# Global-attention scores: both heads of a pair in one scoring unit, with the GT layout, the PG ring and the unit schedule adjusted

A Trainium2 kernel in raw Bass, reviewed for correctness before it was run.

## The reference

~~~python
import numpy as np
import jax
import jax.numpy as jnp
def _softmax(x, axis=-1):
    return jax.nn.softmax(x, axis=axis)
def _gelu(x):
    return jax.nn.gelu(x, approximate=True)
def _silu(x):
    return jax.nn.silu(x)
def _sigmoid(x):
    return jax.nn.sigmoid(x)
def _layernorm(x, axis=-1, eps=1e-05):
    m = jnp.mean(x, axis=axis, keepdims=True)
    v = jnp.var(x, axis=axis, keepdims=True)
    return (x - m) / jnp.sqrt(v + eps)
def _scatter_add(tgt, idx, src, axis=0):
    return tgt.at[idx].add(src)
def _segment_sum(src, seg, n):
    return jax.ops.segment_sum(src, seg, n)
kernel_name = 'mk_sandwich_d1_jaxref_r4_44d4f3'
def setup_inputs(seed: int=0):
    np.random.seed(seed)
    _w = jnp.asarray
    def _L0_attn_setup():
        import jax, jax.numpy as jnp
        import numpy as np
        import math
        HIDDEN = 512
        NUM_HEADS = 16
        HEAD_DIM = HIDDEN // NUM_HEADS
        BATCH = 2
        SEQ = 1024
        BLOCK = 128
        TOPK = 64
        NEG = -1000000000.0
        def _split_heads(x):
            n, t, _ = x.shape
            return x.reshape(n, t, NUM_HEADS, HEAD_DIM).transpose(0, 2, 1, 3)
        def _local_attention(q, k, v):
            n, h, t, d = q.shape
            nb = t // BLOCK
            half = BLOCK // 2
            qb = q.reshape(n, h, nb, BLOCK, d)
            win = jnp.arange(nb)[:, None] * BLOCK - half + jnp.arange(2 * BLOCK)[None, :]
            valid = (win >= 0) & (win < t)
            winc = jnp.clip(win, 0, t - 1)
            kb = k[:, :, winc, :]
            vb = v[:, :, winc, :]
            scores = jnp.einsum('nhbqd,nhbkd->nhbqk', qb, kb) / math.sqrt(d)
            scores = jnp.where(valid[None, None, :, None, :], scores, NEG)
            probs = jax.nn.softmax(scores, axis=-1)
            ctx = jnp.einsum('nhbqk,nhbkd->nhbqd', probs, vb)
            return ctx.reshape(n, h, t, d)
        def _global_index(q):
            n, h, t, d = q.shape
            norm = jnp.linalg.norm(q, axis=-1)
            _, top_idx = jax.lax.top_k(norm, TOPK - 2)
            bos = jnp.zeros((n, h, 1), jnp.int32)
            eos = jnp.full((n, h, 1), t - 1, jnp.int32)
            return jnp.concatenate([bos, top_idx.astype(jnp.int32), eos], axis=-1)
        key = jax.random.key(seed)
        ks = jax.random.split(key, 7)
        s = 1.0 / math.sqrt(HIDDEN)
        return {'hidden_states': jax.random.normal(ks[0], (BATCH, SEQ, HIDDEN), jnp.float32), 'Wq': jax.random.normal(ks[1], (HIDDEN, HIDDEN), jnp.float32) * s, 'bq': jnp.zeros((HIDDEN,), jnp.float32), 'Wk': jax.random.normal(ks[2], (HIDDEN, HIDDEN), jnp.float32) * s, 'bk': jnp.zeros((HIDDEN,), jnp.float32), 'Wv': jax.random.normal(ks[3], (HIDDEN, HIDDEN), jnp.float32) * s, 'bv': jnp.zeros((HIDDEN,), jnp.float32)}
    _L0_attn_in = _L0_attn_setup()
    def _L0_ffn_setup():
        import jax, jax.numpy as jnp
        import numpy as np
        B, S, D = (4, 512, 512)
        E = 8
        H = 704
        CAP_F = 1.0
        def _moe(x, Wg, W1, W3, W2, sw1, sw3, sw2):
            b, sl, d = x.shape
            T = b * sl
            C = int(CAP_F * T / E)
            xt = x.reshape(T, d)
            probs = jax.nn.softmax(xt @ Wg, axis=-1)
            eidx = jnp.argmax(probs, axis=-1)
            gate = jnp.take_along_axis(probs, eidx[:, None], 1)[:, 0]
            oh = jax.nn.one_hot(eidx, E, dtype=jnp.int32)
            pos = (jnp.cumsum(oh, axis=0) * oh).sum(-1) - 1
            keep = pos < C
            flat = jnp.where(keep, eidx * C + pos, E * C)
            xd = jnp.zeros((E * C, d), x.dtype).at[flat].set(xt, mode='drop')
            xd = xd.reshape(E, C, d)
            h = jax.nn.silu(jnp.einsum('ecd,edh->ech', xd, W1)) * jnp.einsum('ecd,edh->ech', xd, W3)
            oe = jnp.einsum('ech,ehd->ecd', h, W2).reshape(E * C, d)
            out = jnp.take(oe, jnp.minimum(flat, E * C - 1), axis=0)
            out = out * (gate * keep.astype(x.dtype))[:, None]
            shared = jax.nn.silu(xt @ sw1) * (xt @ sw3) @ sw2
            return (out + shared).reshape(b, sl, d)
        key = jax.random.key(seed)
        ks = jax.random.split(key, 8)
        s = lambda fan: 1.0 / np.sqrt(fan)
        return {'x': jax.random.normal(ks[0], (B, S, D), jnp.float32), 'Wg': jax.random.normal(ks[1], (D, E), jnp.float32) * s(D), 'W1': jax.random.normal(ks[2], (E, D, H), jnp.float32) * s(D), 'W3': jax.random.normal(ks[3], (E, D, H), jnp.float32) * s(D), 'W2': jax.random.normal(ks[4], (E, H, D), jnp.float32) * s(H), 'sw1': jax.random.normal(ks[5], (D, H), jnp.float32) * s(D), 'sw3': jax.random.normal(ks[6], (D, H), jnp.float32) * s(D), 'sw2': jax.random.normal(ks[7], (H, D), jnp.float32) * s(H)}
    _L0_ffn_in = _L0_ffn_setup()
    _d = {'L0_attn_hidden_states': _L0_attn_in['hidden_states'], 'L0_attn_Wq': _L0_attn_in['Wq'], 'L0_attn_bq': _L0_attn_in['bq'], 'L0_attn_Wk': _L0_attn_in['Wk'], 'L0_attn_bk': _L0_attn_in['bk'], 'L0_attn_Wv': _L0_attn_in['Wv'], 'L0_attn_bv': _L0_attn_in['bv'], 'L0_ffn_Wg': _L0_ffn_in['Wg'], 'L0_ffn_W1': _L0_ffn_in['W1'], 'L0_ffn_W3': _L0_ffn_in['W3'], 'L0_ffn_W2': _L0_ffn_in['W2'], 'L0_ffn_sw1': _L0_ffn_in['sw1'], 'L0_ffn_sw3': _L0_ffn_in['sw3'], 'L0_ffn_sw2': _L0_ffn_in['sw2']}
    _x0 = _d['L0_attn_hidden_states']
    _d['L0_attn_hidden_states'] = jax.random.normal(jax.random.fold_in(jax.random.key(seed), 1), (2, 1024, 512), dtype=_x0.dtype)
    del _x0
    return _d
def reference(L0_attn_hidden_states, L0_attn_Wq, L0_attn_bq, L0_attn_Wk, L0_attn_bk, L0_attn_Wv, L0_attn_bv, L0_ffn_Wg, L0_ffn_W1, L0_ffn_W3, L0_ffn_W2, L0_ffn_sw1, L0_ffn_sw3, L0_ffn_sw2):
    def _L0_attn_ref(hidden_states, Wq, bq, Wk, bk, Wv, bv):
        import jax, jax.numpy as jnp
        import numpy as np
        import math
        HIDDEN = 512
        NUM_HEADS = 16
        HEAD_DIM = HIDDEN // NUM_HEADS
        BATCH = 2
        SEQ = 1024
        BLOCK = 128
        TOPK = 64
        NEG = -1000000000.0
        def _split_heads(x):
            n, t, _ = x.shape
            return x.reshape(n, t, NUM_HEADS, HEAD_DIM).transpose(0, 2, 1, 3)
        def _local_attention(q, k, v):
            n, h, t, d = q.shape
            nb = t // BLOCK
            half = BLOCK // 2
            qb = q.reshape(n, h, nb, BLOCK, d)
            win = jnp.arange(nb)[:, None] * BLOCK - half + jnp.arange(2 * BLOCK)[None, :]
            valid = (win >= 0) & (win < t)
            winc = jnp.clip(win, 0, t - 1)
            kb = k[:, :, winc, :]
            vb = v[:, :, winc, :]
            scores = jnp.einsum('nhbqd,nhbkd->nhbqk', qb, kb) / math.sqrt(d)
            scores = jnp.where(valid[None, None, :, None, :], scores, NEG)
            probs = jax.nn.softmax(scores, axis=-1)
            ctx = jnp.einsum('nhbqk,nhbkd->nhbqd', probs, vb)
            return ctx.reshape(n, h, t, d)
        def _global_index(q):
            n, h, t, d = q.shape
            norm = jnp.linalg.norm(q, axis=-1)
            _, top_idx = jax.lax.top_k(norm, TOPK - 2)
            bos = jnp.zeros((n, h, 1), jnp.int32)
            eos = jnp.full((n, h, 1), t - 1, jnp.int32)
            return jnp.concatenate([bos, top_idx.astype(jnp.int32), eos], axis=-1)
        q = _split_heads(hidden_states @ Wq + bq)
        k = _split_heads(hidden_states @ Wk + bk)
        v = _split_heads(hidden_states @ Wv + bv)
        n, h, t, d = q.shape
        ctx = _local_attention(q, k, v)
        idx = _global_index(q)
        qg = jnp.take_along_axis(q, idx[..., None], axis=-2)
        g_scores = jnp.einsum('nhqd,nhkd->nhqk', qg, k) / math.sqrt(d)
        g_probs = jax.nn.softmax(g_scores, axis=-1)
        g_ctx = jnp.einsum('nhqk,nhkd->nhqd', g_probs, v)
        bn = jnp.arange(n)[:, None, None]
        bh = jnp.arange(h)[None, :, None]
        ctx = ctx.at[bn, bh, idx].set(g_ctx)
        out = ctx.transpose(0, 2, 1, 3).reshape(n, t, h * d)
        return out
    def _L0_ffn_ref(x, Wg, W1, W3, W2, sw1, sw3, sw2):
        import jax, jax.numpy as jnp
        import numpy as np
        B, S, D = (4, 512, 512)
        E = 8
        H = 704
        CAP_F = 1.0
        def _moe(x, Wg, W1, W3, W2, sw1, sw3, sw2):
            b, sl, d = x.shape
            T = b * sl
            C = int(CAP_F * T / E)
            xt = x.reshape(T, d)
            probs = jax.nn.softmax(xt @ Wg, axis=-1)
            eidx = jnp.argmax(probs, axis=-1)
            gate = jnp.take_along_axis(probs, eidx[:, None], 1)[:, 0]
            oh = jax.nn.one_hot(eidx, E, dtype=jnp.int32)
            pos = (jnp.cumsum(oh, axis=0) * oh).sum(-1) - 1
            keep = pos < C
            flat = jnp.where(keep, eidx * C + pos, E * C)
            xd = jnp.zeros((E * C, d), x.dtype).at[flat].set(xt, mode='drop')
            xd = xd.reshape(E, C, d)
            h = jax.nn.silu(jnp.einsum('ecd,edh->ech', xd, W1)) * jnp.einsum('ecd,edh->ech', xd, W3)
            oe = jnp.einsum('ech,ehd->ecd', h, W2).reshape(E * C, d)
            out = jnp.take(oe, jnp.minimum(flat, E * C - 1), axis=0)
            out = out * (gate * keep.astype(x.dtype))[:, None]
            shared = jax.nn.silu(xt @ sw1) * (xt @ sw3) @ sw2
            return (out + shared).reshape(b, sl, d)
        return _moe(x, Wg, W1, W3, W2, sw1, sw3, sw2)
    x = L0_attn_hidden_states
    x = x + _layernorm(_L0_attn_ref(_layernorm(x, axis=-1), L0_attn_Wq, L0_attn_bq, L0_attn_Wk, L0_attn_bk, L0_attn_Wv, L0_attn_bv), axis=-1)
    x = x + _layernorm(_L0_ffn_ref(_layernorm(x, axis=-1), L0_ffn_Wg, L0_ffn_W1, L0_ffn_W3, L0_ffn_W2, L0_ffn_sw1, L0_ffn_sw3, L0_ffn_sw2), axis=-1)
    return x
_drawn_inputs = setup_inputs
def setup_inputs(seed=0):
    import zlib
    import numpy as np
    out = dict(_drawn_inputs(seed))
    spreads = {'L0_attn_bq': (0.0, 0.1), 'L0_attn_bk': (0.0, 0.1), 'L0_attn_bv': (0.0, 0.1)}
    factors = {}
    for name, (base, spread) in spreads.items():
        noise = np.random.default_rng([zlib.crc32(name.encode()), seed]).standard_normal(out[name].shape)
        drawn = base * np.exp(spread * noise) if base else spread * noise
        out[name] = jnp.asarray(drawn.astype(out[name].dtype))
    for name, factor in factors.items():
        out[name] = (out[name] * factor).astype(out[name].dtype)
    return out
~~~

## The kernel before

This version passed the check below.

Parts that the change does not touch are left out, as marked.

~~~python
from contextlib import ExitStack
import concourse.bass as bass
from concourse import mybir
ALU = mybir.AluOpType
ACT = mybir.ActivationFunctionType
AXX = mybir.AxisListType.X
F32 = mybir.dt.float32
F32R = mybir.dt.float32r
BF16 = mybir.dt.bfloat16
U32 = mybir.dt.uint32
P = 128
T = 2048
SEQ = 1024
D = 512
HEADS = 16
HD = 32
NB = 8
E = 8
H = 704
CAP = 256
TOP = 62
EPS = 1e-5
SCALE = HD ** -0.5
FAR = 4096.0
FAR_ROW = 1048576.0
class Mark:
    def __init__(self, sem, count):
        self.sem, self.count = sem, count
class Slot:
    def __init__(self, sem):
        self.sem, self.count = sem, 0
    def next(self):
        self.count += 16
        return Mark(self.sem, self.count)
class Ring:
    def __init__(self, bufs, slots=None, first=()):
        self.bufs, self.n = bufs, -1
        self.busy = [list(first) for _ in bufs]
# ... lines 39 to 44 left out
class Queues:
    def __init__(self, sems):
        self.q = {e: [] for e in ("pe", "dve", "act", "pool", "sp")}
        self.sem = sems
        self.count = {e: 0 for e in sems}
    def do(self, e, fn, after=(), mark=True):
        inc = None
        out = None
# ... lines 53 to 76 left out
def sandwich(nc, x, wq, bq, wk, bk, wv, bv, wg, w1, w3, w2, s1, s3, s2, out):
    xf = x.rearrange("b t d -> (b t) d")
    outf = out.rearrange("b t d -> (b t) d")
    qd = nc.dram_tensor("scr_q", (2, D, T), F32, kind="Internal").ap()
    kd = nc.dram_tensor("scr_k", (2, D, T), F32, kind="Internal").ap()
    vd = nc.dram_tensor("scr_v", (T, 2 * D), F32, kind="Internal").ap()
    qtok = nc.dram_tensor("scr_qtok", (T, D), F32, kind="Internal").ap()
    ctxd = nc.dram_tensor("scr_ctx", (T, D), F32, kind="Internal").ap()
    x1d = nc.dram_tensor("scr_x1", (T, D), F32, kind="Internal").ap()
    shd = nc.dram_tensor("scr_sh", (T, D), F32, kind="Internal").ap()
    xdd = nc.dram_tensor("scr_xd", (E * CAP, D), F32, kind="Internal").ap()
    h2d = nc.dram_tensor("scr_h2", (T // 2, D), F32, kind="Internal").ap()
    oed = nc.dram_tensor("scr_oe", (E * CAP, D), F32, kind="Internal").ap()
    qrows = qtok.rearrange("t (h d) -> (t h) d", d=HD)
    crows = ctxd.rearrange("t (h d) -> (t h) d", d=HD)
    with ExitStack() as top:
        sems = {e: top.enter_context(nc.semaphore(f"s_{e}")) for e in ("pe", "dve", "act", "pool")}
        Q = Queues(sems)
        do, dma = Q.do, Q.dma
        names = iter(range(1000))
        def slot():
            return Slot(top.enter_context(nc.semaphore(f"d{next(names)}")))
        def sb(stack, name, shape, dt=F32):
            return stack.enter_context(nc.sbuf_tensor(name, shape, dt))
        banks = [top.enter_context(nc.psum_tensor(f"bank{i}", [P, 512], F32)) for i in range(6)]
        wide = top.enter_context(nc.psum_tensor("wide", [P, 1024], F32))
        def f(ap):
            return ap.bitcast(F32)
        def copy(e, dst, src, after):
            if e == "act":
                return do(e, lambda g: g.activation(dst, src, ACT.Copy), after)
            return do(e, lambda g: g.tensor_copy(dst, src), after)
        def tt(dst, a, b, op, after, e="dve"):
            return do(e, lambda g: g.tensor_tensor(dst, a, b, op), after)
        def ts(dst, a, s1_, s2_, op0, op1, after, e="dve"):
            if op1 is None:
                return do(e, lambda g: g.tensor_scalar(dst, a, s1_, None, op0), after)
            return do(e, lambda g: g.tensor_scalar(dst, a, s1_, s2_, op0, op1), after)
        def act(dst, src, fn, after, **kw):
            return do("act", lambda g: g.activation(dst, src, fn, **kw), after)
        def red(dst, src, op, after):
            return do("dve", lambda g: g.tensor_reduce(dst, src, AXX, op), after)
        def mm(ps, a, b, start, stop, after=(), mark=False):
            return do("pe", lambda g: g.matmul(ps, a, b, start=start, stop=stop, skip_group_check=True),
                      after, mark=mark)
        def tr(ps, a, idn, after=(), mark=False):
            return do("pe", lambda g: g.transpose(ps, a, idn), after, mark=mark)
        def split(hi, lo, src, e_hi, after):
# ... lines 125 to 136 left out
        FG = sb(top, "FG", [P, 16], U32)
        GK = sb(top, "GK", [P, 16])
        GC = sb(top, "GC", [P, 16, HD])
        ISC = sb(top, "ISC", [P, 2, 8], U32)
        rb = sb(top, "R13", [P, 4, 2 * H])
        r2 = sb(top, "R2", [P, 6, D])
        CXB = [sb(top, f"CX{i}", [P, D]) for i in range(3)]
        XXB = [sb(top, f"XX{i}", [P, D]) for i in range(5)]
        STC = Ring([sb(top, f"STC{i}", [P, 16]) for i in range(4)])
# ... lines 146 to 150 left out
        IG = sb(early, "IG", [P, 2, 8], U32)
        G = sb(early, "G", [P, 16, HD])
# ... lines 153 to 177 left out
        NRM = [sb(early, f"NRM{b}", [16, SEQ]) for b in range(2)]
        TV = [sb(early, f"TV{b}", [16, 64]) for b in range(2)]
        TI = [sb(early, f"TI{b}", [16, 64], U32) for b in range(2)]
        IDF = [sb(early, f"IDF{b}", [16, 64]) for b in range(2)]
        FD = [sb(early, f"FD{b}", [16, 2, 64]) for b in range(2)]
        FS = [sb(early, f"FS{b}", [16, 2, 64]) for b in range(2)]
        EQ = [sb(early, f"EQ{b}", [16, 2, 64]) for b in range(2)]
        RC = sb(early, "RC", [16, 2])
# ... lines 186 to 198 left out
        def norm_scale(src, st, after):
# ... lines 200 to 202 left out
            return do("pool", lambda g: g.tensor_tensor(st[:, 2:3], st[:, 3:4], mhalf[:, :], ALU.pow), [a, m_half])
        def product3(ps, lh, ll, rh, rl, start, stop, after=(), mark=False):
            mm(ps, lh, rh, start, False, after)
            mm(ps, lh, rl, False, False)
# ... lines 207 to 232 left out
        QS = Ring(QS0, [slot() for _ in QS0])
        KS = Ring(KS0, [slot() for _ in KS0])
        VS = Ring(VS0, [slot() for _ in VS0])
# ... lines 236 to 246 left out
        def load_head(n, after=()):
# ... lines 248 to 258 left out
            heads[n] = dict(qi=qi, q=qb, ki=ki, k=kb, mq=mq, mk=mk)
        def load_v(m, after=()):
            b, q4 = divmod(m, 4)
            vi, vb, vfree = VS.take()
# ... lines 263 to 277 left out
        with ExitStack() as st:
            xr = Ring([r2[:, i, :] for i in range(4)], [slot() for _ in range(4)])
            zt = r2[:, 4, :]
            WH = sb(st, "WH", [P, 4, 3 * D], F32R)
            WL = sb(st, "WL", [P, 4, 3 * D], F32R)
# ... lines 283 to 285 left out
            HT = Ring([sb(st, f"HT{i}", [P, 2, 4, 512], F32R) for i in range(2)])
# ... lines 287 to 467 left out
            def topk_round(b, r):
                N_, V_, I_ = NRM[b], TV[b], TI[b]
# ... lines 470 to 477 left out
            def topk_step(u):
# ... lines 479 to 484 left out
                if u in (41, 44):
                    topk_round(1, (u - 41) // 3)
            def topk_rows(b, tb, tfree):
                F_, D_, S_f, E_ = IDF[b], FD[b], FS[b], EQ[b]
                a = copy("dve", F_[:, :], TI[b][:, :], [tk[b]["m"]])
# ... lines 490 to 499 left out
                tr(tb[:, 0:16], D_[:, :, :].rearrange("p a b -> p (a b)"), ident[0:16, 0:16], [af] + tfree)
                m_t = tr(tb[:, 16:32], S_f[:, :, :].rearrange("p a b -> p (a b)"), ident[0:16, 0:16], [s_], mark=True)
                for o, dst in ((0, IG), (16, ISC)):
                    v = tb[:, o:o + 16].rearrange("p (g s) -> p g s", s=2)
                    for s in range(2):
                        m = copy("dve", dst[64 * s:64 * s + 64, b, :], v[64 * s:64 * s + 64, :, s], [m_t])
                m_ig[b] = m
                return m
# ... lines 508 to 517 left out
            m_zero = stores[0]
            fence_ps = [do("pe", lambda g: g.matmul(ps_n[:, 0:2], ident[:, :], ident[:, 0:2], start=True, stop=True),
                           [m_nrm[-1]]), Q_last(Q, "dve"), Q_last(Q, "act")]
            fence = fence_ps + [m_ig[0], m_zero]
            fence += qkstore[-4:] + qtstore[-2:] + vstore[-4:]
        CX = Ring(CXB, [slot() for _ in CXB], first=fence)
        XX = Ring(XXB, [slot() for _ in XXB], first=fence)
# ... lines 525 to 536 left out
        def h_mean(t):
            if t + 2 < 16 and t != 3:
                load_tile(t + 2)
            ci, cb, mc, xi, xb, mx_ = loads[t]
            si, sb_, sf = STC.take()
            hs[t] = dict(si=si, sb=sb_, m_r=norm_scale(cb[:, :], sb_, [mc] + sf))
        def h_x1(t):
            ci, cb, mc, xi, xb, mx_ = loads[t]
            d = hs[t]
            sb_ = d["sb"]
            m_n = ts(cb[:, :], cb[:, :], sb_[:, 0:1], sb_[:, 2:3], ALU.subtract, ALU.mult, [d["m_r"]])
            m_x1 = tt(xb[:, :], xb[:, :], cb[:, :], ALU.add, [m_n, mx_], e="pool")
            CX.busy[ci].append(m_x1)
            m_s = dma("sp", x1_slots[t % 4], lambda g: g.dma_start(x1d[t * P:(t + 1) * P, :], xb[:, :]),
                      [m_x1] + ([x1_marks[t - 4]] if t >= 4 else []))
            x1_marks.append(m_s)
            XX.busy[xi].append(m_s)
            d["m_x1"] = m_x1
        def h_mean2(t):
            d = hs[t]
            d["m_r"] = norm_scale(loads[t][4][:, :], d["sb"], [d["m_x1"]])
        with ExitStack() as st:
            def ring(name, n, shape, dt=F32, slots=False, first=fence_ps):
                return Ring([sb(st, f"{name}{i}", shape, dt) for i in range(n)],
                            [slot() for _ in range(n)] if slots else None, first=first)
            for r, shape in ((QS, [96, SEQ]), (KS, [96, SEQ]), (VS, [P, 9, 2, 192])):
                for i in range(len(r.bufs), 2 if r is VS else 4):
                    r.bufs.append(sb(st, f"late{next(names)}", shape, F32R))
                    r.busy.append(list(fence))
                    r.slots.append(slot())
            PT = ring("PT", 4, [P, 2, 6, P], F32R)
            PTG = ring("PTG", 3, [P, 2, 512], F32R)
            PP = ring("PP", 4, [P, 2, 256])
            ST = ring("ST", 6, [P, 4, 2, 2])
            OS = ring("OS", 2, [P, 256])
            OT = ring("OT", 2, [P, 4, HD])
            PG = ring("PG", 2, [P, SEQ], first=fence)
            SG = ring("SG", 2, [P, 4], first=fence)
            GS = sb(st, "GS", [P, 8, 96], F32R)
            GT = sb(st, "GT", [96, 16, P], F32R)
            CT = ring("CT", 8, [P, 2, P], slots=True, first=fence)
            S_ = Ring(banks[0:2], first=fence_ps)
            T_ = Ring(banks[2:4], first=fence_ps)
            O_ = Ring(banks[4:6], first=fence_ps)
            W_ = Ring([wide], first=fence_ps)
            begun = fence
            for b in PT.bufs:
                m_z = do("pool", lambda g, b=b: g.memset(f(b[:, :, 1, :]), 0.0), fence_ps)
                m_z = do("pool", lambda g, b=b: g.memset(f(b[:, :, 4, :]), 0.0), fence_ps)
            for b in VS.bufs:
                m_z = do("pool", lambda g, b=b: g.memset(f(b[:, :, :, 0:64]), 0.0), begun)
            m_zpt = m_z
            def stack_q(b):
                r = slice(8 * b, 8 * b + 8)
                a1 = copy("dve", GS[:, :, 32:64], G[:, r, :], gm[8 * b + 4:8 * b + 8] + begun + gs_busy)
                a2 = copy("dve", GS[:, :, 64:96], G[:, r, :], [])
                a3 = tt(GS[:, :, 0:32], G[:, r, :], f(GS[:, :, 32:64]), ALU.subtract, [a1])
                wi, wb, wfree = W_.take()
                for k in range(8):
                    m_t = tr(wb[0:96, k * P:(k + 1) * P], f(GS[:, k, :]), ident[:, :],
                             [a2, a3] + wfree + begun, mark=(k == 7))
                gs_busy[:] = [m_t]
                m_gt[b] = copy("act", GT[:, r, :], wb[0:96, :].rearrange("p (r t) -> p r t", r=8), [m_t])
                W_.busy[wi].append(m_gt[b])
            gs_busy = []
            ct, ctx_stored, gp = {}, {}, {}
            pairs = {}
            def no(self):
                pass
            class Local:
                def __init__(self, i, p, s):
                    self.i, self.p, self.s = i, p, s
                    self.n = 2 * i + s
                def scores(self):
                    n, p, s = self.n, self.p, self.s
                    hd = heads[n]
                    self.si, sbk, sfree = S_.take()
                    if s == 0:
                        sti, stb, stfree = ST.take()
                        pairs[self.i, p] = dict(sti=sti, st=stb, stfree=stfree)
                    self.g = pairs[self.i, p]
                    stb, stfree = self.g["st"], self.g["stfree"]
                    for a in range(2):
                        i = 2 * p + a
                        lo, hi = max(0, 128 * i - 64), min(SEQ, 128 * i + 192)
                        c0 = a * 256 + (64 if i == 0 else 0)
                        m_s = mm(sbk[:, c0:c0 + hi - lo], hd["q"][:, i * P:(i + 1) * P], hd["k"][:, lo:hi],
                                 True, True, [hd["mq"], hd["mk"]] + sfree, mark=(a == 1))
                    self.v = sbk[:, :].rearrange("p (a c) -> p a c", a=2)
                    self.rng = [(64, 256) if p == 0 and a == 0 else (0, 192) if p == 3 and a == 1 else (0, 256)
                                for a in range(2)]
                    if p in (0, 3):
                        for a in range(2):
                            l, r = self.rng[a]
                            m_x = red(stb[:, 0, a, s:s + 1], self.v[:, a, l:r], ALU.max, [m_s] + stfree)
                    else:
                        m_x = red(stb[:, 0, :, s], self.v, ALU.max, [m_s] + stfree)
                    self.m_b = ts(stb[:, 1, :, s], stb[:, 0, :, s], -SCALE, None, ALU.mult, None, [m_x])
                    if p == 3:
                        QS.busy[hd["qi"]].append(m_s)
                        KS.busy[hd["ki"]].append(m_s)
                def exps(self):
                    stb = self.g["st"]
                    s = self.s
                    self.pi, self.P, pfree = PP.take()
                    for a in range(2):
                        l, r = self.rng[a]
                        self.m_e = act(self.P[:, a, l:r], self.v[:, a, l:r], ACT.Exp, [self.m_b] + pfree,
                                       bias=stb[:, 1, a, s:s + 1], scale=SCALE, accum_out=stb[:, 2, a, s:s + 1])
                    S_.busy[self.si].append(self.m_e)
                def turn(self):
                    p = self.p
                    self.ti, tb, tfree = T_.take()
                    self.pti, self.pt, ptfree = PT.take()
                    self.rows = []
                    for a in range(2):
                        for half in range(2):
                            l = half * 128
                            r = l + 128
                            if p == 0 and a == 0 and half == 0:
                                l = 64
                            if p == 3 and a == 1 and half == 1:
                                r = 192
                            k = 2 * a + half
                            self.rows.append(r - l)
                            m_t = tr(tb[0:r - l, k * P:(k + 1) * P], self.P[:, a, l:r], ident[:, :],
                                     [self.m_e] + tfree, mark=(k == 3))
                    PP.busy[self.pi].append(m_t)
                    if p == 0:
# ... lines 666 to 689 left out
                def values(self):
                    n, p, s, g_ = self.n, self.p, self.s, self.g
                    V = vq[n // 4]
                    j = n % 4
                    if s == 0:
                        g_["oi"], g_["o"], g_["ofree"] = O_.take()
                    ob = g_["o"]
                    for t in (1, 0, 2):
                        rows = self.rows[(0, 1, 3)[t]]
                        for l in range(2):
                            first = t == 1 and l == 0
                            c0 = 128 * s
                            c1 = c0 + 128 - 64 * s - 32 * l
                            w = V["v"][0:rows, 2 * p + t, j // 2, c0:c1]
                            m_o = mm(ob[0:c1 - c0, 0:256], w,
                                     self.pt[0:rows, l, 2 * t:2 * t + 2, :], first and s == 0,
                                     s == 1 and t == 2 and l == 1,
                                     self.m_pt + [V["m"], m_zpt] + g_["ofree"], mark=(t == 2 and l == 1))
                    PT.busy[self.pti].append(m_o)
                    if s == 0:
                        return
                    self.oi, self.os, fr = OS.take()
                    self.m_c = copy("act", self.os[:, :], ob[:, 0:256], [m_o] + fr)
                def finish(self):
                    if self.s == 0:
                        return
                    i, p, g_ = self.i, self.p, self.g
                    stb, ob = g_["st"], g_["o"]
                    for a in range(2):
                        m_t = tr(ob[:, 256 + a * P:256 + (a + 1) * P], self.os[:, a * P:(a + 1) * P], swap[:, :],
                                 [self.m_c, m_swap], mark=(a == 1))
                    OS.busy[self.oi].append(m_t)
                    m_r = do("dve", lambda g: g.reciprocal(stb[:, 3, :, :], stb[:, 2, :, :]), [self.m_e])
                    oi, ot, otfree = OT.take()
                    m_a = red(ot[:, :, :], ob[:, 256:512].rearrange("p (k v d) -> p k d v", v=2, d=HD), ALU.add,
                              [m_t] + otfree)
                    O_.busy[g_["oi"]].append(m_a)
                    b, i8 = divmod(i, 8)
                    if i % 2 == 0:
                        ct[p] = CT.take()
                    ci, cb, cfree = ct[p]
                    c0 = 64 * (i % 2)
                    m_f = tt(cb[:, :, c0:c0 + 64].rearrange("p a (s d) -> p a s d", s=2),
                             ot[:, :, :].rearrange("p (a s) d -> p a s d", a=2),
                             stb[:, 3, :, :].unsqueeze(3).broadcast_to([P, 2, 2, HD]), ALU.mult,
                             [m_a, m_r] + cfree, e="pool")
                    OT.busy[oi].append(m_f)
                    ST.busy[g_["sti"]].append(m_f)
                    if i % 2 == 1:
                        r0 = b * SEQ + 256 * p
                        h0 = (i8 // 2) * P
                        m = dma("sp", CT.slots[ci], lambda g: g.dma_start(
                            ctxd[r0:r0 + 256, h0:h0 + P].rearrange("(a p) c -> p a c", p=P), cb[:, :, :]), [m_f])
                        CT.busy[ci].append(m)
                        ctx_stored.setdefault(i // 2, []).append(m)
            def turn_hi(parts, after):
                for src, hi, lo in parts:
                    a = copy("act", hi, src, after)
                return a
            def turn_lo(parts, m_hi):
                for src, hi, lo in parts:
                    b = tt(lo, src, f(hi), ALU.subtract, [m_hi])
                return b
            class GlobalScores:
                def __init__(self, i, s):
                    self.i, self.s = i, s
                def scores(self):
                    i, s = self.i, self.s
                    hd = heads[2 * i + s]
                    self.wi, wb, wfree = W_.take()
                    self.wb = wb
                    rows = slice(64 * s, 64 * s + 64)
                    if s == 0:
                        pgi, pg, pgfree = PG.take()
                        sgi, sg, sgfree = SG.take()
                        gp[i] = dict(pgi=pgi, pg=pg, free=pgfree + sgfree, sgi=sgi, sg=sg)
                    g_ = gp[i]
                    for c in range(2):
                        m_s = mm(wb[:, c * 512:(c + 1) * 512], GT[:, i, :], hd["k"][:, c * 512:(c + 1) * 512],
                                 True, True, [hd["mk"], m_gt[i // 8]] + wfree, mark=(c == 1))
                    KS.busy[hd["ki"]].append(m_s)
                    sg = g_["sg"]
                    m_x = red(sg[rows, 0:1], wb[rows, :], ALU.max, [m_s] + g_["free"])
                    self.m_b = ts(sg[rows, 1:2], sg[rows, 0:1], -SCALE, None, ALU.mult, None, [m_x])
                def exps(self):
                    g_ = gp[self.i]
                    sg = g_["sg"]
                    rows = slice(64 * self.s, 64 * self.s + 64)
                    m = act(g_["pg"][rows, :], self.wb[rows, :], ACT.Exp, [self.m_b] + g_["free"],
                            bias=sg[rows, 1:2], scale=SCALE, accum_out=sg[rows, 2:3])
                    g_["m_e", self.s] = m
                    W_.busy[self.wi].append(m)
                turn = rest = values = finish = no
            class GlobalValues:
                def __init__(self, i, r):
                    self.i, self.r = i, r
                    self.tiles = [[0, 1, 2, 3], [4, 5, 6, 7], [8]][r]
                scores = exps = no
                def turn(self):
                    g_ = gp[self.i]
                    self.ti, tb, tfree = T_.take()
                    self.pti, self.pt, ptfree = PTG.take()
                    for k, t in enumerate(self.tiles):
                        lo, hi = max(0, 128 * t - 64), min(SEQ, 128 * t + 64)
                        m_t = tr(tb[0:hi - lo, k * P:(k + 1) * P], g_["pg"][:, lo:hi], ident[:, :],
                                 [g_["m_e", 0], g_["m_e", 1]] + tfree, mark=(t == self.tiles[-1]))
                    self.parts = [(tb[0:rows, l:r], self.pt[0:rows, 0, l:r], self.pt[0:rows, 1, l:r])
                                  for rows, l, r in ([(64, 0, 128), (128, 128, 512)], [(128, 0, 512)],
                                                     [(64, 0, 128)])[self.r]]
                    if self.r == 2:
                        PG.busy[g_["pgi"]].append(m_t)
                    self.m_hi = turn_hi(self.parts, [m_t] + ptfree)
                rest = Local.rest
                def values(self):
                    i, r = self.i, self.r
                    g_ = gp[i]
                    V = vq[i // 2]
                    ofree = []
                    if r == 0:
                        g_["wi"], g_["w"], ofree = W_.take()
                    w = g_["w"]
                    for k, t in enumerate(self.tiles):
                        rows = 64 if t in (0, 8) else 128
                        m_o = mm(w[:, 0:256].rearrange("p (l q) -> p l q", l=2), V["v"][0:rows, t, i % 2, 64:192],
                                 self.pt[0:rows, :, k * P:(k + 1) * P], t == 0, t == 8,
                                 self.m_pt + [V["m"]] + ofree, mark=(k == len(self.tiles) - 1))
                    PTG.busy[self.pti].append(m_o)
                    if r < 2:
                        return
                    if i % 2 == 1:
                        VS.busy[V["i"]].append(m_o)
                    self.oi, self.os, fr = OS.take()
                    os = self.os
                    m_c = copy("act", os[:, 0:128], w[:, 128:256], [m_o] + fr)
                    self.m_a = tt(os[:, 128:256], w[:, 0:128], os[:, 0:128], ALU.add, [m_c])
                def finish(self):
                    if self.r < 2:
                        return
                    i = self.i
                    g_ = gp[i]
                    w, sg = g_["w"], g_["sg"]
                    m_t = tr(w[:, 512:640], self.os[:, 128:256], ident[:, :], [self.m_a], mark=True)
                    OS.busy[self.oi].append(m_t)
                    m_r = do("dve", lambda g: g.reciprocal(sg[:, 3:4], sg[:, 2:3]), [g_["m_e", 0], g_["m_e", 1]])
                    for s in range(2):
                        rw = slice(64 * s, 64 * s + 64)
                        m_a = red(GC[rw, i, :], w[rw, 512 + 64 * s:576 + 64 * s].rearrange("p (v d) -> p d v", v=2),
                                  ALU.add, [m_t])
                    W_.busy[g_["wi"]].append(m_a)
                    m_f = ts(GC[:, i, :], GC[:, i, :], sg[:, 3:4], None, ALU.mult, None, [m_a, m_r])
                    SG.busy[g_["sgi"]].append(m_f)
                    g_["m_f"] = m_f
                    if i % 2 == 1 and i > 1:
                        scatter_rows(i // 2 - 1)
            sc_slots = [slot() for _ in range(2)]
            sc = []
            def scatter_rows(m):
                for i in (2 * m, 2 * m + 1):
                    b, g = divmod(i, 8)
                    sc.append(dma("pool", sc_slots[i % 2], lambda e, b=b, g=g, i=i: e.indirect_dma_start(
                        out=crows, out_offset=bass.IndirectOffsetOnAxis(ap=ISC[:, b, g:g + 1], axis=0),
                        in_=GC[:, i, :], in_offset=None,
                        bounds_check=T * HEADS - 1, oob_is_err=False),
                        ctx_stored[m] + [gp[i]["m_f"], m_ig[b]] + ([sc[i - 2]] if i >= 2 else [])))
                if m % 4 == 3:
                    ctx_ready[m // 4] = sc[-2:]
            units, hook = [], {}
            for i in range(16):
                hook[len(units)] = i
                local = [Local(i, p, s) for p in range(4) for s in range(2)]
                wide_ = [GlobalScores(i, 0), GlobalScores(i, 1)] + [GlobalValues(i, r) for r in range(3)]
                units += local[0:5] + [wide_[0], local[5], wide_[1], wide_[2], wide_[3], local[6], wide_[4], local[7]]
            U = len(units)
            def rows_1():
                wi, wb, wfree = W_.take()
                W_.busy[wi].append(topk_rows(1, wb, wfree))
                gather_q(1, begun)
            chores = {4: lambda: stack_q(0), 30: rows_1, 56: lambda: stack_q(1)}
            for b in busy13 + busy2:
                b += begun
            for u in range(U + 7):
                if u == 156:
                    load_tile(0)
                    load_tile(1)
                if u < U:
                    if u in hook:
                        i = hook[u]
                        if i < 15:
                            load_head(2 * i + 2)
                            load_head(2 * i + 3)
                    if u % 13 == 10 and 30 < u < 110:
                        n = u // 13 - 2
                        (load_13 if n < 3 else load_2)(0, n % 3)
                    if u % 13 == 6 and (u // 13) % 2 == 0 and u // 26 + 1 < 8:
                        load_v(u // 26 + 1)
                    units[u].scores()
                if u % 4 == 2 and 6 <= u < 30:
                    topk_round(1, 2 + (u - 6) // 4)
                if 0 <= u - 5 < U:
                    units[u - 5].values()
                if 0 <= u - 6 < U:
                    units[u - 6].finish()
                if 0 <= u - 1 < U:
                    units[u - 1].exps()
                if 0 <= u - 2 < U:
                    units[u - 2].turn()
                if 0 <= u - 3 < U:
                    units[u - 3].rest()
                if u >= 160 and u % 4 == 0 and (u - 160) // 4 < 12:
                    t, what = divmod((u - 160) // 4, 3)
                    (h_mean, h_x1, h_mean2)[what](t)
                if u in chores:
                    chores[u]()
            scatter_rows(7)
            fence = [gp[15]["m_f"], Q_last(Q, "pe"), Q_last(Q, "act"), Q_last(Q, "dve"), Q_last(Q, "pool")]
            fence_ct = ctx_stored[7]
        early.close()
        with ExitStack() as st:
            XT = Ring([sb(st, f"XT{i}", [P, 2, 4, 512], F32R) for i in range(2)])
            XL = Ring([sb(st, f"XL{i}", [P, 4, P]) for i in range(2)])
            H2 = sb(st, "H2", [P, 7, D])
            CUM = sb(st, "CUM", [P, 17, E])
            W13H = sb(st, "W13H", [P, 4, 2 * H], F32R)
            W13L = sb(st, "W13L", [P, 4, 2 * H], F32R)
            W2H = sb(st, "W2H", [P, 6, D], F32R)
            W2L = sb(st, "W2L", [P, 6, D], F32R)
            HH = sb(st, "HH", [P, 2, 6, 512], F32R)
            h2s = [slot() for _ in range(2)]
            SIL = Ring([sb(st, f"SIL{i}", [P, 512]) for i in range(2)], first=fence_ct)
            OUTR = Ring([sb(st, f"OUTR{i}", [P, D]) for i in range(2)], [slot() for _ in range(2)],
                        first=fence_ct)
            LG = sb(st, "LG", [P, 10, 4, E])
            LS = sb(st, "LS", [P, 12, 4])
            XP = sb(st, "XP", [P, 16, E])
            XS = sb(st, "XS", [P, 2, 16])
            CUMB = sb(st, "CUMB", [P, 4, E], BF16)
            OHB = sb(st, "OHB", [P, 4, E], BF16)
            FSI = sb(st, "FSI", [P, 16], U32)
            UP = Ring(banks[0:4])
            DN = Ring([wide[:, 0:512], wide[:, 512:1024]])
            TPC = Ring([banks[4]])
            MSC = Ring([banks[5]])
            begun = fence
            free13 = [[] for _ in range(11)]
            free2 = [[] for _ in range(6)]
            w13 = [[] for _ in range(11)]
            w2m = [[] for _ in range(6)]
            def split_13(j, c, e_hi):
                s = slice(c * P, (c + 1) * P)
                g = (c if c < 6 else c - 6) // 2
                w13[c] = split(W13H[:, :, s], W13L[:, :, s], rb[:, :, s], e_hi, [m13[j, g]] + free13[c] + begun)
                busy13[g] += w13[c]
            def split_2(j, m, e_hi):
                r = slice(0, P) if m < 5 else slice(64, P)
                w2m[m] = split(W2H[r, m, :], W2L[r, m, :], r2[r, m, :], e_hi, [m2[j, m // 2]] + free2[m] + begun + fence_ct)
                busy2[m // 2] += w2m[m]
            hfree = [[] for _ in range(6)]
            def up(XTb, x0, xready, N, step):
                ready = []
                for m in range(6):
                    pa_i, pa, f1 = UP.take()
                    if m < 5:
                        pb_i, pb, f2 = UP.take()
                        tiles = ((pa, m, f1), (pb, 6 + m, f2))
                        busy = (pa_i, pb_i)
                    else:
                        tiles = ((pa, 5, f1),)
                        busy = (pa_i,)
                    for ps, c, fr in tiles:
                        s = slice(c * P, (c + 1) * P)
                        for k in range(4):
                            m_p = product3(ps[:, 0:N], W13H[:, k, s], W13L[:, k, s], XTb[:, 0, k, x0:x0 + N],
                                           XTb[:, 1, k, x0:x0 + N], k == 0, k == 3, fr + w13[c] + xready,
                                           mark=(k == 3))
                        free13[c] = [m_p]
                    if m < 5:
                        a_in, b_in, r = pa[:, 0:N], pb[:, 0:N], slice(0, P)
                    else:
                        a_in, b_in, r = pa[0:64, 0:N], pa[64:P, 0:N], slice(64, P)
                    si, sl, sf = SIL.take()
                    m_s = act(sl[r, 0:N], a_in, ACT.Silu, [m_p] + sf)
                    m_h = tt(sl[r, 0:N], b_in, sl[r, 0:N], ALU.mult, [m_s])
                    for q in busy:
                        UP.busy[q].append(m_h)
# ... lines 974 to 977 left out
                return m_p, ready
            def down(tiles, hready, take):
                for t0 in range(0, tiles, 2):
                    got = [DN.take() for _ in range(2)]
# ... lines 982 to 1006 left out
            scat, h2_marks = [], []
            def turned(src, dst, col, after, free, ring=None):
                ring = ring or TPC
                ti, tb, tf = ring.take()
# ... lines 1011 to 1080 left out
            def route_count(g4):
# ... lines 1082 to 1088 left out
                L = LG[:, 1, :, :]
# ... lines 1090 to 1228 left out
            for q, (job, g) in enumerate(passes):
                d_ = xt[q]
                N = 256 if 1 <= job <= 8 else 512
# ... lines 1232 to 1320 left out
_INS = ['L0_attn_hidden_states', 'L0_attn_Wq', 'L0_attn_bq', 'L0_attn_Wk', 'L0_attn_bk', 'L0_attn_Wv', 'L0_attn_bv',
        'L0_ffn_Wg', 'L0_ffn_W1', 'L0_ffn_W3', 'L0_ffn_W2', 'L0_ffn_sw1', 'L0_ffn_sw3', 'L0_ffn_sw2']
_OUTS = [((2, 1024, 512), 'float32')]
def kernel(**inputs):
# ... lines 1325 to 1330 left out
    for name in _INS:
        a = _np.ascontiguousarray(inputs[name])
        arrays[f"in_{name}_dram"] = a
        args.append(nc.dram_tensor(f"in_{name}_dram", a.shape, _mybir.dt.from_np(a.dtype), kind="ExternalInput").ap())
    for i, (shape, dtype) in enumerate(_OUTS):
        dt = _mybir.dt.from_np(_np.dtype(dtype))
        args.append(nc.dram_tensor(f"out_{i}_dram", shape, dt, kind="ExternalOutput").ap())
# ... lines 1338 to 1342 left out
~~~

## The change

The global-query scores of a head pair used to be computed by two units, each running all 128 query columns against one head's keys and using only half the output rows. The change stores the stationary operand as head 0's 64 columns, 64 zero columns, then head 1's 64 columns. Two accumulating matmuls per PSUM bank then put both heads' scores on their own partition halves, and one max, one scale and one Exp cover all 128 rows. Each pair now takes 12 units instead of 13, so the chores, weight loads, value loads and early tile work are re-timed, and PG drops to one buffer to pay for the wider GT.

~~~diff
--- before.py
+++ after.py
@@ -569,12 +569,12 @@
             PP = ring("PP", 4, [P, 2, 256])
             ST = ring("ST", 6, [P, 4, 2, 2])
             OS = ring("OS", 2, [P, 256])
             OT = ring("OT", 2, [P, 4, HD])
-            PG = ring("PG", 2, [P, SEQ], first=fence)
+            PG = ring("PG", 1, [P, SEQ], first=fence)
             SG = ring("SG", 2, [P, 4], first=fence)
             GS = sb(st, "GS", [P, 8, 96], F32R)
-            GT = sb(st, "GT", [96, 16, P], F32R)
+            GT = sb(st, "GT", [96, 16, 192], F32R)
             CT = ring("CT", 8, [P, 2, P], slots=True, first=fence)
             S_ = Ring(banks[0:2], first=fence_ps)
             T_ = Ring(banks[2:4], first=fence_ps)
             O_ = Ring(banks[4:6], first=fence_ps)
@@ -585,8 +585,9 @@
                 m_z = do("pool", lambda g, b=b: g.memset(f(b[:, :, 4, :]), 0.0), fence_ps)
             for b in VS.bufs:
                 m_z = do("pool", lambda g, b=b: g.memset(f(b[:, :, :, 0:64]), 0.0), begun)
             m_zpt = m_z
+            m_zgt = do("pool", lambda g: g.memset(f(GT[:, :, 64:128]), 0.0), fence)
             def stack_q(b):
                 r = slice(8 * b, 8 * b + 8)
                 a1 = copy("dve", GS[:, :, 32:64], G[:, r, :], gm[8 * b + 4:8 * b + 8] + begun + gs_busy)
                 a2 = copy("dve", GS[:, :, 64:96], G[:, r, :], [])
@@ -595,9 +596,10 @@
                 for k in range(8):
                     m_t = tr(wb[0:96, k * P:(k + 1) * P], f(GS[:, k, :]), ident[:, :],
                              [a2, a3] + wfree + begun, mark=(k == 7))
                 gs_busy[:] = [m_t]
-                m_gt[b] = copy("act", GT[:, r, :], wb[0:96, :].rearrange("p (r t) -> p r t", r=8), [m_t])
+                m_gt[b] = copy("act", GT[:, r, :].rearrange("p r (z t) -> p r z t", z=3)[:, :, 0:3:2, :],
+                               wb[0:96, :].rearrange("p (r z t) -> p r z t", r=8, z=2), [m_t] + begun)
                 W_.busy[wi].append(m_gt[b])
             gs_busy = []
             ct, ctx_stored, gp = {}, {}, {}
             pairs = {}
@@ -750,36 +752,33 @@
                 for src, hi, lo in parts:
                     b = tt(lo, src, f(hi), ALU.subtract, [m_hi])
                 return b
             class GlobalScores:
-                def __init__(self, i, s):
-                    self.i, self.s = i, s
+                def __init__(self, i):
+                    self.i = i
                 def scores(self):
-                    i, s = self.i, self.s
-                    hd = heads[2 * i + s]
+                    i = self.i
                     self.wi, wb, wfree = W_.take()
                     self.wb = wb
-                    rows = slice(64 * s, 64 * s + 64)
-                    if s == 0:
-                        pgi, pg, pgfree = PG.take()
-                        sgi, sg, sgfree = SG.take()
-                        gp[i] = dict(pgi=pgi, pg=pg, free=pgfree + sgfree, sgi=sgi, sg=sg)
-                    g_ = gp[i]
+                    pgi, pg, pgfree = PG.take()
+                    sgi, sg, sgfree = SG.take()
+                    gp[i] = dict(pgi=pgi, pg=pg, free=pgfree + sgfree, sgi=sgi, sg=sg)
                     for c in range(2):
-                        m_s = mm(wb[:, c * 512:(c + 1) * 512], GT[:, i, :], hd["k"][:, c * 512:(c + 1) * 512],
-                                 True, True, [hd["mk"], m_gt[i // 8]] + wfree, mark=(c == 1))
-                    KS.busy[hd["ki"]].append(m_s)
-                    sg = g_["sg"]
-                    m_x = red(sg[rows, 0:1], wb[rows, :], ALU.max, [m_s] + g_["free"])
-                    self.m_b = ts(sg[rows, 1:2], sg[rows, 0:1], -SCALE, None, ALU.mult, None, [m_x])
+                        for s in range(2):
+                            hd = heads[2 * i + s]
+                            m_s = mm(wb[:, c * 512:(c + 1) * 512], GT[:, i, 64 * s:64 * s + 128],
+                                     hd["k"][:, c * 512:(c + 1) * 512], s == 0, s == 1,
+                                     [hd["mk"], m_gt[i // 8], m_zgt] + wfree, mark=(c == 1))
+                            if c == 1:
+                                KS.busy[hd["ki"]].append(m_s)
+                    m_x = red(sg[:, 0:1], wb[:, :], ALU.max, [m_s] + gp[i]["free"])
+                    self.m_b = ts(sg[:, 1:2], sg[:, 0:1], -SCALE, None, ALU.mult, None, [m_x])
                 def exps(self):
                     g_ = gp[self.i]
                     sg = g_["sg"]
-                    rows = slice(64 * self.s, 64 * self.s + 64)
-                    m = act(g_["pg"][rows, :], self.wb[rows, :], ACT.Exp, [self.m_b] + g_["free"],
-                            bias=sg[rows, 1:2], scale=SCALE, accum_out=sg[rows, 2:3])
-                    g_["m_e", self.s] = m
-                    W_.busy[self.wi].append(m)
+                    g_["m_e"] = act(g_["pg"][:, :], self.wb[:, :], ACT.Exp, [self.m_b] + g_["free"],
+                                    bias=sg[:, 1:2], scale=SCALE, accum_out=sg[:, 2:3])
+                    W_.busy[self.wi].append(g_["m_e"])
                 turn = rest = values = finish = no
             class GlobalValues:
                 def __init__(self, i, r):
                     self.i, self.r = i, r
@@ -791,9 +790,9 @@
                     self.pti, self.pt, ptfree = PTG.take()
                     for k, t in enumerate(self.tiles):
                         lo, hi = max(0, 128 * t - 64), min(SEQ, 128 * t + 64)
                         m_t = tr(tb[0:hi - lo, k * P:(k + 1) * P], g_["pg"][:, lo:hi], ident[:, :],
-                                 [g_["m_e", 0], g_["m_e", 1]] + tfree, mark=(t == self.tiles[-1]))
+                                 [g_["m_e"]] + tfree, mark=(t == self.tiles[-1]))
                     self.parts = [(tb[0:rows, l:r], self.pt[0:rows, 0, l:r], self.pt[0:rows, 1, l:r])
                                   for rows, l, r in ([(64, 0, 128), (128, 128, 512)], [(128, 0, 512)],
                                                      [(64, 0, 128)])[self.r]]
                     if self.r == 2:
@@ -829,9 +828,9 @@
                     g_ = gp[i]
                     w, sg = g_["w"], g_["sg"]
                     m_t = tr(w[:, 512:640], self.os[:, 128:256], ident[:, :], [self.m_a], mark=True)
                     OS.busy[self.oi].append(m_t)
-                    m_r = do("dve", lambda g: g.reciprocal(sg[:, 3:4], sg[:, 2:3]), [g_["m_e", 0], g_["m_e", 1]])
+                    m_r = do("dve", lambda g: g.reciprocal(sg[:, 3:4], sg[:, 2:3]), [g_["m_e"]])
                     for s in range(2):
                         rw = slice(64 * s, 64 * s + 64)
                         m_a = red(GC[rw, i, :], w[rw, 512 + 64 * s:576 + 64 * s].rearrange("p (v d) -> p d v", v=2),
                                   ALU.add, [m_t])
@@ -856,33 +855,33 @@
             units, hook = [], {}
             for i in range(16):
                 hook[len(units)] = i
                 local = [Local(i, p, s) for p in range(4) for s in range(2)]
-                wide_ = [GlobalScores(i, 0), GlobalScores(i, 1)] + [GlobalValues(i, r) for r in range(3)]
-                units += local[0:5] + [wide_[0], local[5], wide_[1], wide_[2], wide_[3], local[6], wide_[4], local[7]]
+                wide_ = [GlobalScores(i)] + [GlobalValues(i, r) for r in range(3)]
+                units += local[0:5] + [wide_[0], local[5], wide_[1], wide_[2], local[6], wide_[3], local[7]]
             U = len(units)
             def rows_1():
                 wi, wb, wfree = W_.take()
                 W_.busy[wi].append(topk_rows(1, wb, wfree))
                 gather_q(1, begun)
-            chores = {4: lambda: stack_q(0), 30: rows_1, 56: lambda: stack_q(1)}
+            chores = {4: lambda: stack_q(0), 28: rows_1, 52: lambda: stack_q(1)}
             for b in busy13 + busy2:
                 b += begun
             for u in range(U + 7):
-                if u == 156:
+                if u == 136:
                     load_tile(0)
                     load_tile(1)
                 if u < U:
                     if u in hook:
                         i = hook[u]
                         if i < 15:
                             load_head(2 * i + 2)
                             load_head(2 * i + 3)
-                    if u % 13 == 10 and 30 < u < 110:
-                        n = u // 13 - 2
+                    if u % 12 == 10 and 30 < u < 100:
+                        n = u // 12 - 2
                         (load_13 if n < 3 else load_2)(0, n % 3)
-                    if u % 13 == 6 and (u // 13) % 2 == 0 and u // 26 + 1 < 8:
-                        load_v(u // 26 + 1)
+                    if u % 12 == 6 and (u // 12) % 2 == 0 and u // 24 + 1 < 8:
+                        load_v(u // 24 + 1)
                     units[u].scores()
                 if u % 4 == 2 and 6 <= u < 30:
                     topk_round(1, 2 + (u - 6) // 4)
                 if 0 <= u - 5 < U:
@@ -894,10 +893,10 @@
                 if 0 <= u - 2 < U:
                     units[u - 2].turn()
                 if 0 <= u - 3 < U:
                     units[u - 3].rest()
-                if u >= 160 and u % 4 == 0 and (u - 160) // 4 < 12:
-                    t, what = divmod((u - 160) // 4, 3)
+                if u >= 140 and u % 4 == 0 and (u - 140) // 4 < 12:
+                    t, what = divmod((u - 140) // 4, 3)
                     (h_mean, h_x1, h_mean2)[what](t)
                 if u in chores:
                     chores[u]()
             scatter_rows(7)
~~~

## The check

The check is the build for the chip, then a run in the instruction-level simulator with its race detector on. The run must end, and the outputs must be finite and agree with the reference within bounds. The ways it can end:

A. it passes
B. a data race: two accesses to the same memory (SBUF, PSUM or DRAM) that nothing orders, a PSUM bank conflict among them
C. a semaphore race: a wait that different increments can meet, or an increment or clear that is not ordered with a wait and can change what the wait sees
D. deadlock or hang: instructions wait on each other for ever, whether the build finds the cycle, the simulator stops, or the run times out
E. NaN or inf turns up in an output or on the way
F. wrong values: finite, but they differ from the reference by more than the check allows
G. a read of memory that was never written or still holds another tile's data, or an access out of bounds
H. the build refuses the kernel: no space, an operand or instruction that the hardware rules do not allow, or a check of the builder such as low-precision accumulation
I. the chip stops the program with an error

## The review, before the run

**GT contents.** The copy writes `[:, :, 0:3:2, :]` of `(z t)` with z=3, which is columns 0:64 and 128:192. Its source is `(r z t)` with r=8, z=2, t=64, so both sides are [96, 8, 2, 64]. The memset fills 64:128 for all 16 pairs. Slice `64*s:64*s+128` is therefore [head 0 | 0] or [0 | head 1]. Every matmul waits on `m_gt[i // 8], m_zgt`. The copy of `stack_q(0)` and the memset are not ordered with each other, but their bytes are disjoint. Memset through `f(...)` into an F32R tile is already done for VS and PT.

**PSUM accumulation.** Per bank c, s=0 has start and s=1 adds. Both write all 128 rows of the same 512 columns, and nothing else enters that bank between them. The added terms are zero times finite keys, so values match the old ones. The max waits on the last marked matmul (c=1, s=1), and PE order covers the rest.

**`wide`, one buffer, block i starting at 12i.**
- GlobalScores takes it at +5 and frees it at +6.
- GlobalValues 0 takes it at +12 (unit 7, values five later).
- GlobalValues 2 frees it in finish at +16. The next take is at +17.
- `stack_q(0)` at u=4 precedes the take at 5.
- `rows_1` at 28 and `stack_q(1)` at 52 follow the finishes at 28 and 52, since chores run last in an iteration. They precede the takes at 29 and 53.

**PG, now one buffer.** It is taken at 12i+5 and written by Exp at +6. Transposes read it at +9, +10 and +12, and the last mark goes to `PG.busy` at +12. The next take at +17 sees that mark, and `exps` waits on `g_["free"]`. SG is released at +16 and its slot returns two blocks later.

**K and Q rings.** `KS.busy` gets a marked matmul for each head at c=1. The last local use is unit 11, and `load_head` reuses the slot at the next hook. Four slots suffice.

**V ring.** For quad m-2 the recorded release is GlobalValues 2 at 24m-21, yet Local 7 still reads V at 24m-20. Nothing in VS.busy shows that read. Its finish at 24m-19 puts a ctx store on the sp queue that waits on `m_f`, and `load_v` comes at 24m-18. The old distances were the same: 26m-22, 26m-21 and 26m-20. The implicit order is preserved.

**Other rings.**
- O_: takes at 5, 7, 9, 14; finishes at 7, 9, 12, 17. Two banks suffice.
- OS: takes at 6, 8, 11, 15, 16, each after the finish that frees its slot.
- PT is read at unit+5 and retaken no earlier than unit+6.
- T_ and S_ keep their margins; ST and PTG lose one trip and are still released well before they are retaken.

**Schedule counts.**
- Weight loads fall at u=34, 46, 58, 70, 82, 94, so n=0..5.
- `load_v` runs at 6, 30, ..., 150, for m=1..7.
- Top-k rounds 2..7 end at u=26, before `rows_1` at 28.
- `ctx_ready[0]` is set at 12*9+16=124, before `load_tile(0)` at 136.
- The 12 early `h_*` steps run at 140..184, inside the loop's end at 199.

**Deadlock.** Each added or moved wait names a mark created earlier in program order, and engines run in order. No stale `m_e, s` key remains in the visible code.

**Space and reuse.** PG gives back 4096 bytes per partition and GT adds 16*64*4 = 4096. The fence_ps rings keep their addresses. What moves is SG, GS and the start of GT; all first writes there wait on `fence` or `begun`.

**Uninitialised reads.** All 1024 columns and 128 rows of `wide` are written before the max and Exp. PG is written whole before its transposes.

**Least trust.** The stepped four-dimension copy into GT in `stack_q`: the step slice must be accepted with count 2, and the race detector must see the interleaved memset as disjoint. Three free dimensions already occur in the reduce `p k d v`, and a strided memset precedent exists in VS.

Chances: A 89%, B 4%, C 1%, D 1%, E 0.5%, F 1.5%, G 1%, H 1.5%, I 0.5%.
Forecast: A.

## The result

The version passed the check.

## Why

The run passed. No earlier try and no run with a part left out is shown, so the reasons below come from the printed code.

**Accumulation in `wide`.** For each bank `c`, the inner loop issues `s == 0, s == 1` as start and stop. Head 0 uses columns 0:128 of `GT[:, i, 64 * s:64 * s + 128]`, which is its 64 queries followed by zeros. Head 1 uses 64:192, which is zeros followed by its 64 queries. Each output row receives one real product and one sum of zeros.

The PSUM page of the Trainium skill says a starting matmul clears the written bits over the whole bank on the quadrants it writes. Starting both matmuls would therefore have overwritten rows 0:64 with zeros. Head 0's scores would then be finite but wrong (not run).

**Contents of GT.** The `0:3:2` slice fills columns 0:64 and 128:192, and the memset fills 64:128. Nothing printed orders the copy of `stack_q(0)` with the memset, and they need no order, because no byte is shared. Every matmul waits on both: `[hd["mk"], m_gt[i // 8], m_zgt]`. Without `m_zgt` in that list nothing printed would order the memset before the first read (not run).

**The single `wide` buffer.** With twelve units to a block and block i starting at 12i:
- The score unit takes it at 12i+5 and releases it in `exps` at 12i+6.
- `GlobalValues` 0 takes it at 12i+12, and `finish` of `GlobalValues` 2 releases it at 12i+16.
- The next block takes it at 12i+17.

The chores run last in a trip. At u=28 and u=52 they follow the releases of blocks 1 and 3 and precede the takes at 29 and 53. A chore at u=29 would have taken the buffer after the scores took it and before `exps` recorded a release at u=30. Nothing printed would then have made the chore's transposes wait for that Exp (not run).

**One PG buffer.** The last transposes of PG are traced at 12i+12, where `PG.busy[g_["pgi"]].append(m_t)` records them. The next take, at 12i+17, hands that mark to the Exp through `g_["free"]`.

There is a second order too. The next score matmuls wait on `wfree`, the mark of `m_a` or, after the chores at 28 and 52, the mark of a chore whose transposes waited on `m_a`. That reduce follows a PE transpose issued after every PG transpose of the block. The Exp waits for those scores through `m_b`, so the second PG buffer allowed no overlap that the single `wide` buffer does not already forbid.

**Head and value rings.** `KS.busy` gets a marked matmul for both heads at `c == 1`, and PE order covers the unmarked ones. `load_head` reuses the slots one block later, after local unit 11 has recorded its own release.

The V release in `GlobalValues` 2 comes one trip before Local 7 reads the same V. The spacing of read, context store and `load_v` is the same as before.

**Space.** One PG buffer is 4096 bytes per partition. GT grows by 16 × 64 × 4 = 4096 bytes.

**Not settled.** Most of the body of `load_v` is left out, so the printed lines do not show which queue reloads V or what orders it after Local 7. `Ring.take` and the allocator are also left out. The pass shows that the detector reported nothing on this run; it does not name the edge that protects V.

## On a chip

Nothing shown ran on a chip, so the float32r results and the timing of the twelve-unit schedule there stay open. The scores now rest on two matmuls accumulating in one bank; the PSUM page of the Trainium skill describes that as supported when the first one starts the group, and warns that a mistake in the bits gives wrong numbers with no error.

## The review in hindsight

The forecast was right. What decided it was redoing ring takes and releases with 12 units in place of 13, above all for `wide`: releases at 28 and 52, chores last in the trip, takes at 29 and 53. The bank-by-bank reading of start and stop, and the check that the memset and the stepped copy share no byte, closed the two new risks.

One step claimed more than the code shows. For V the review says the context store on the sp queue comes before `load_v` and concludes "The implicit order is preserved." The store orders the reload of V only if `load_v` issues its DMA on the same queue, and most of its body is left out. The comparison with the old distances was the sounder argument, since the earlier version passed with the same spacing; the queue should have been named as an assumption. The statement that the `fence_ps` rings "keep their addresses" likewise assumes an allocator that is not printed.

The review also missed that PG was protected twice: the single `wide` buffer already orders the next Exp after the last transposes of PG.

## What to carry to other kernels

When a change removes a unit from a software pipeline, recompute the trip of every take and release of each shared buffer, and put hand-placed trip numbers only where the buffer is free. When two matmuls are merged into one output by zero padding, check that only the first one starts the bank and that every reader waits on both the data and the zeros. Before counting a dropped buffer as a risk, look for another single buffer that already serialises the same producer and consumer.
